# Four-layer network: attention, a recurrent layer and routed expert feed-forward blocks

A Trainium2 kernel in Tile, and a series of changes to it. Each change is traced through the code, then its result is given.

The kernel walks 16 attention units for each of layers 0, 2 and 3 (four batches times four head groups), and `ahead` issues the score jobs 24 steps before the `s2` steps that use them. PE forms scores and projections in PSUM, ScalarE exponentiates and copies, VectorE and GpSimd do elementwise work and indirect row moves, and SP loads weights. Other work, such as layer 1, the routing and the expert blocks, is written as generators in two queues, `urgent` and `tasks`; `fill` steps them beside the scores, and `need` steps them until a condition holds. PSUM is shared by tags: three banks for "f", four for "s1" (scores and "w" tiles) and one for the accumulator `acc`. Slots and semaphores follow the dependencies of the issued instructions, while SP keeps its program order.

## The inputs

The reference program's inputs, by name, type and shape:

~~~text
L0_attn_x: float32 [4, 512, 128]
L0_attn_Wq: float32 [128, 128]
L0_attn_Wk: float32 [128, 128]
L0_attn_Wv: float32 [128, 128]
L0_attn_Wo: float32 [128, 128]
L0_attn_W_down_kv: float32 [128, 32]
L0_attn_W_up_k: float32 [32, 128]
L0_attn_W_up_v: float32 [32, 128]
L0_ffn_U1: float32 [128, 32]
L0_ffn_V1: float32 [32, 512]
L0_ffn_b1: float32 [512]
L0_ffn_U2: float32 [512, 32]
L0_ffn_V2: float32 [32, 128]
L0_ffn_b2: float32 [128]
L1_attn_u: float32 [128]
L1_attn_W: float32 [384, 128]
L1_attn_b: float32 [384]
L1_attn_gamma: float32 [128]
L1_attn_beta: float32 [128]
L1_ffn_w_gate: float32 [352, 128]
L1_ffn_w_up: float32 [352, 128]
L1_ffn_w_down: float32 [128, 352]
L2_attn_basis_q: float32 [32, 128]
L2_attn_phase_q: float32 [128, 32]
L2_attn_amp_q: float32 [128, 32]
L2_attn_basis_k: float32 [32, 128]
L2_attn_phase_k: float32 [128, 32]
L2_attn_amp_k: float32 [128, 32]
L2_attn_basis_v: float32 [32, 128]
L2_attn_phase_v: float32 [128, 32]
L2_attn_amp_v: float32 [128, 32]
L2_attn_basis_o: float32 [32, 128]
L2_attn_phase_o: float32 [128, 32]
L2_attn_amp_o: float32 [128, 32]
L2_ffn_router_w: float32 [128, 32]
L2_ffn_w_gate: float32 [32, 128, 96]
L2_ffn_w_up: float32 [32, 128, 96]
L2_ffn_w_down: float32 [32, 96, 128]
L2_ffn_sh_gate: float32 [128, 256]
L2_ffn_sh_up: float32 [128, 256]
L2_ffn_sh_down: float32 [256, 128]
L2_ffn_sh_gate_w: float32 [128, 1]
L3_attn_wq: float32 [128, 128]
L3_attn_bq: float32 [128]
L3_attn_wk: float32 [128, 128]
L3_attn_bk: float32 [128]
L3_attn_wv: float32 [128, 128]
L3_attn_bv: float32 [128]
L3_attn_wo: float32 [128, 128]
L3_attn_bo: float32 [128]
L3_attn_rot_cos: float32 [512, 4]
L3_attn_rot_sin: float32 [512, 4]
L3_ffn_Wg: float32 [128, 16]
L3_ffn_W1: float32 [16, 128, 256]
L3_ffn_b1: float32 [16, 256]
L3_ffn_W11: float32 [16, 128, 256]
L3_ffn_b11: float32 [16, 256]
L3_ffn_W2: float32 [16, 256, 128]
L3_ffn_b2: float32 [16, 128]
L3_ffn_Ws1: float32 [128, 512]
L3_ffn_bs1: float32 [512]
L3_ffn_Ws11: float32 [128, 512]
L3_ffn_bs11: float32 [512]
L3_ffn_Ws2: float32 [512, 128]
L3_ffn_bs2: float32 [128]
~~~

## The kernel

This version passes the check below. Parts that the changes do not touch are left out, as marked.

~~~python
import math
from collections import deque
from contextlib import ExitStack
import numpy as np
import concourse.bass as bass
import concourse.tile as tile
from concourse import mybir
from concourse.masks import make_identity
from concourse._compat import with_exitstack
F32 = mybir.dt.float32
FR = mybir.dt.float32r
BF = mybir.dt.bfloat16
I32 = mybir.dt.int32
U32 = mybir.dt.uint32
AF = mybir.ActivationFunctionType
ALU = mybir.AluOpType
AX = mybir.AxisListType
PSUM = bass.MemoryType.PSUM
DRAM = bass.MemoryType.DRAM
B, T, D = 4, 512, 128
H, HD = 16, 8
NC = 4
NT = B * T // 128
VW = 12
EPS = 1e-5
CLAMP = 1e4
MAGIC = 12582912.0
DECAY = 1e-4
GELU_C = 0.044715
SCALE0 = 1.0 / (float(np.sqrt(np.float32(D))) + 1e-8)
SCORE_LIMIT = 5e3
RESIDUAL_LIMIT = 2e-11
MOE = {2: dict(E=32, K=4, N=96, W=320), 3: dict(E=16, K=2, N=48, W=772)}
LEAD = 6
WAIT = 1e9
RATE = {0: 1.5, 2: 8, 3: 8}
COST = {'l1': 0.7, 'route': 0.5, 'moe2': 0.9, 'moe3': 1.0, 'sh3': 2.0}
PS_BUFS = {"f": 3, "s1": 4, "av": 1}
TM = {"w": "s1", "s2": "s1"}
def build(tc, A, out, layers, strict, ok):
    nc = tc.nc
    V, S, G, PE, SP = nc.vector, nc.scalar, nc.gpsimd, nc.tensor, nc.sync
    tag_ = "S" if strict else ""
    ctx = ExitStack()
    def open_pool(stack, name, bufs=1, **kw):
        return stack.enter_context(tc.tile_pool(name=name + tag_, bufs=bufs, **kw))
    const = open_pool(ctx, "const")
    psum = open_pool(ctx, "psum", space=PSUM)
    dram = open_pool(ctx, "dram", space=DRAM)
    work = open_pool(ctx, "work", 2)
    pools = {"late": ExitStack()}
    ctx.enter_context(pools["late"])
    pools["p1"] = ExitStack()
    pools["p0"] = ExitStack()
    p1 = None if strict else open_pool(pools["p1"], "p1", reuse_waits="tile")
    p0 = open_pool(pools["p0"], "p0", reuse_waits="tile")
    late = None
    cnt = [0]
    def sb(shape, dt, tag, bufs=2, pool=None):
        cnt[0] += 1
        return (pool or work).tile(list(shape), dt, tag=tag, name=f"{tag}_{cnt[0]}{tag_}", bufs=bufs)
    def cst(shape, dt, nm, pool=None):
        return (pool or const).tile(list(shape), dt, tag=nm, name=nm + tag_)
    def ps(tag="f"):
        cnt[0] += 1
        return psum.tile([128, 512], F32, tag=TM.get(tag,tag), name=f"{tag}_{cnt[0]}{tag_}", bufs=PS_BUFS[TM.get(tag,tag)])
    def load(name, pool=None, dt=F32, eng=None):
        t = cst(A[name].shape, dt, f"w_{name}", pool)
        (eng or SP).dma_start(t, A[name])
        return t
    def blk(ap, c):
        return ap[:, c * 128 : (c + 1) * 128]
    def permuted(ap):
        return ap.rearrange("p (i k j) -> p k j i", i=32, k=4, j=4)
    def kji(ap):
        return ap.rearrange("p (k j i) -> p k j i", k=4, j=4)
    def cd(ap):
        return ap.rearrange("p (c d) -> p c d", c=NC)
    def rows(j):
        return slice(32 * j, 32 * j + 32)
    def drain(g):
        for _ in g:
            pass
    x = [sb([128, NC, D], F32, f"x{b}", 1) for b in range(B)]
    def load_x(b):
        src = A["x"][b].rearrange("(i k j) d -> j i k d", i=32, k=4, j=4)
        for j in range(4):
            (SP, S)[j % 2].dma_start(x[b][rows(j)], src[j])
# ... lines 89 to 99 left out
    if 0 in layers:
# ... lines 101 to 107 left out
        kadd = load("c_kadd", p0, eng=S)
        dec = load("c_decay", p0) if not strict else None
    mrow = load("c_mrow", eng=S)
    for b in range(1, B):
        load_x(b)
    xn, xT, qts, done = {}, {}, {}, set()
    def layernorm(src, dst):
        st = sb([128, NC, 6], F32, "ln_st")
# ... lines 116 to 127 left out
    def transpose4(src, tag="f"):
        p = ps(tag)
        for c in range(NC):
            PE.transpose(blk(p, c), src[:, c, :], ident)
        return p
    def norm_T(b, natural):
        xn[b] = sb([128, NC, D], F32, f"xn{b}", 1)
        layernorm(x[b], xn[b])
        yield
        p = transpose4(xn[b], "w" if natural else "f")
        xT[b] = sb([128, T], F32, f"xT{b}", 1)
        if natural:
            S.activation(permuted(xT[b]), kji(p), AF.Copy)
        else:
            S.activation(xT[b], p, AF.Copy)
        yield
    def split(dst_h, dst_l, p, scale=1.0):
        S.activation(dst_h, p, AF.Copy, scale=scale)
        V.scalar_tensor_tensor(dst_l, p, scale, dst_h.bitcast(F32), ALU.mult, ALU.subtract)
    if 0 in layers:
        drain(norm_T(0, True))
    idv = ident.rearrange("p (g j d) -> p g j d", g=4, j=4)
    def selector(nm, blocks):
        t = cst([128, 4, 4, 4, 8], FR, nm)
        V.memset(t.bitcast(F32), 0.0)
        for k in blocks:
            V.tensor_copy(t[:, :, :, k, :], idv)
        return t.rearrange("p g j k d -> p g (j k d)")
    selq_h = selector("selq_h", (0, 2))
    selq_l = selector("selq_l", (1,))
    selk_h = selector("selk_h", (0, 1))
    selk_l = selector("selk_l", (2,))
    def static(nm, n, shape, dt, init=None):
        r = []
        for i in range(n):
            t = cst(shape, dt, f"{nm}{i}")
            G.memset(t.bitcast(F32) if dt == FR else t, 0.0)
            if init is not None:
                init(t)
            r.append(t)
        return r
    rings = {
        "vaug": static("vaug", 2, [128, NC, H, VW], F32, lambda t: G.memset(t[:, :, :, 8:9], 1.0)),
# ... lines 171 to 175 left out
    acc = psum.tile([128, 512], F32, tag="av", name="av" + tag_, bufs=1)
    V.memset(acc, 0.0)
    def ring(k):
        turn[k] += 1
        return rings[k][turn[k] % len(rings[k])]
    class Unit:
        pass
    def v_dense(b, wv_):
        va = ring("vaug")
        p = ps("w")
        for c in range(NC):
            PE.matmul(blk(p, c), lhsT=blk(xT[b], c), rhs=wv_, start=True, stop=True)
        V.tensor_copy(va[:, :, :, 0:8], p.rearrange("p (c h d) -> p c h d", c=4, d=8))
        return va
    def pack(u):
        L, g, st = u.layer, u.g, u.batch
        if L == 3:
            qa, ka = st["Q"], st["K"]
            gs = slice(g * 128, (g + 1) * 128)
            u.q = lambda r, c: qa[r, c, gs]
            u.kall = lambda r: ka[r, :, gs]
            u.qall = qa[:, :, gs]
            return
        a = st["A"]
        qp = sb([128, T], FR, "qp")
        p = ps("w")
        PE.matmul(p, lhsT=selq_h[:, g, :], rhs=a[:, 0, :], start=True, stop=False)
        PE.matmul(p, lhsT=selq_l[:, g, :], rhs=a[:, 1, :], start=False, stop=True)
        S.copy(qp, p)
        kp = sb([128, T], FR, "kp")
        p = ps("w")
        PE.matmul(p, lhsT=selk_h[:, g, :], rhs=a[:, 2, :], start=True, stop=False)
        PE.matmul(p, lhsT=selk_l[:, g, :], rhs=a[:, 3, :], start=False, stop=True)
        if L == 0:
            V.tensor_tensor(kp, p, kadd, ALU.add)
        else:
            S.activation(kp, p, AF.Identity, bias=mrow)
        u.q = lambda r, c: blk(qp[r], c)
        u.kall = lambda r: kp[r]
        u.qall = qp
    def s1(u, c, j):
        if c == 0 and j == 0:
            u.mx = sb([128, NC, 4], F32, "mx", 3)
# ... lines 219 to 230 left out
    def maxima(u):
# ... lines 232 to 238 left out
        E = V if u.layer else G
# ... lines 240 to 260 left out
        else:
# ... lines 262 to 270 left out
            u.q2 = lambda kc: q2
    def s2(u, kc, j):
        if j == 0:
            u.e = getattr(u, "e", {})
# ... lines 275 to 287 left out
    def s2_diag(u, kc):
        p = ps("s2")
        for j in range(4):
            PE.transpose(blk(p, j), u.sdm[kc][:, j, :], ident)
        S.activation(u.e[kc][:, :, kc * 128 : (kc + 1) * 128], p.rearrange("p (j n) -> p j n", j=4), AF.Exp)
    def av(u, kc, half):
        n = slice(256 * half, 256 * half + 256)
        for j in range(4):
            PE.matmul(acc[32 * j : 32 * j + VW, n], lhsT=u.batch["V"][:, kc, 4 * u.g + j, :], rhs=u.e[kc][:, j, n],
                      start=(kc == 0 and half == 0), stop=(kc == NC - 1 and half == 1))
    def normalize(u):
        os = sb([128, 16, 32], F32, "os", 1)
        V.transpose(os.rearrange("p n r -> p (n r)"), acc)
        rec = sb([128, 16, 1], F32, "rec")
        V.reciprocal(rec, os[:, :, 8:9])
        if u.g == 0:
            u.batch["on"] = sb([128, 16, 32], F32, "on", 1)
        V.tensor_tensor(u.batch["on"][:, :, 8 * u.g : 8 * u.g + 8], os[:, :, 0:8], rec.to_broadcast([128, 16, 8]), ALU.mult)
    def heads_out(u):
        oT = sb([128, T], F32, "oT", 1)
        V.transpose(oT, u.batch["on"].rearrange("p n r -> p (n r)"))
        return oT
    def add_out(b, oT, wo):
        p = ps("w")
        for c in range(NC):
            PE.matmul(blk(p, c), lhsT=blk(oT, c), rhs=wo, start=True, stop=True)
        ao = sb([128, NC, D], F32, "ao", 1)
        S.copy(ao, cd(p))
        G.tensor_tensor(x[b], ao, x[b], ALU.add)
# ... lines 317 to 342 left out
    def ffn0(b):
        p = ps()
        PE.matmul(p[:32], lhsT=u1, rhs=xT[b], start=True, stop=True)
        pt = sb([128, T], F32, "kv", 1, p0)[:33]
        G.memset(pt[32:33], 1.0)
        S.copy(pt[:32], p[:32])
        yield
        q = ps()
        for c in range(4):
            p = ps()
            PE.matmul(p, lhsT=blk(v1, c), rhs=pt, start=True, stop=True)
            h = sb([128, T], F32, "f_h", 2, p0)
            S.activation(h, p, AF.Square)
            V.scalar_tensor_tensor(h, h, 1.0 / GELU_C, p, ALU.add, ALU.mult)
            S.activation(h, h, AF.Tanh, scale=GELU_C * math.sqrt(2.0 / math.pi))
            V.scalar_tensor_tensor(h, h, 1.0, p, ALU.add, ALU.mult)
            PE.matmul(q[:32], lhsT=u2[:, c, :], rhs=h, start=(c == 0), stop=(c == 3))
            yield
        qts[b] = sb([33, T], F32, "f_q", 1, p0)
        G.memset(qts[b][32:33], 1.0)
        V.tensor_copy(kji(qts[b][:32]), permuted(q[:32]))
        yield
# ... lines 365 to 380 left out
    def dense0_scaled(b, st):
        bb = sb([128, 4, 384], FR, "B", 1, p0)
        p = ps("w")
        PE.matmul(p, lhsT=w0q, rhs=xT[b], start=True, stop=True)
        for v in range(2):
            w = slice(128 * (1 - v), 128 * (1 - v) + 384)
            t = sb([128, 384], F32, "qv", 1, p0)
            V.scalar_tensor_tensor(t, p[:, w], SCALE0, facs[:, v, w], ALU.mult, ALU.mult)
            S.activation(bb[:, 2 * v, :], t, AF.Copy)
            V.tensor_tensor(bb[:, 2 * v + 1, :], t, bb[:, 2 * v, :].bitcast(F32), ALU.subtract)
        st["B"] = bb
        yield
    def out0(b, oT):
        op = sb([128, T], F32, "oTp", 1, p0)
        S.activation(kji(op), permuted(oT), AF.Copy)
        p = ps("w")
        for c in range(NC):
            PE.matmul(blk(p, c), lhsT=blk(op, c), rhs=w0o, start=True, stop=False)
            PE.matmul(blk(p, c), lhsT=blk(qts[b], c), rhs=v2, start=False, stop=True)
        V.tensor_tensor(x[b], cd(p), x[b], ALU.add)
# ... lines 401 to 415 left out
    def b16(ap):
        return ap.rearrange("p (n k) -> p n k", k=16)
    def tmpq(tag):
        return sb([128, T], F32, tag, 1, p1)
    w1 = cols1 = hb1 = hu = None
    wgu, wdT = [], []
    def consts1():
        nonlocal w1, cols1, hb1, hu
        w1 = load("w1", p1)
        cols1 = w1[:, 384:390]
        hb1 = cst([128, 3], F32, "hb1", p1)
        V.tensor_scalar(hb1, cols1[:, 0:3], 0.5, None, ALU.mult)
        hu = cst([128, 1], F32, "hu", p1)
        V.tensor_scalar(hu, cols1[:, 5:6], 0.5, None, ALU.mult)
    if 1 in layers and not strict:
        consts1()
    def weights1():
        for nm in ("w_gate", "w_up"):
            wT = cst([128, 352], F32, f"l1_{nm}", p1)
            for i in range(3):
                P = min(128, 352 - 128 * i)
# ... lines 437 to 452 left out
        for i in range(3):
            P = min(128, 352 - 128 * i)
# ... lines 455 to 459 left out
    def norm1(b):
        xn[b] = sb([128, NC, D], F32, f"xn{b}", 1)
        layernorm(x[b], xn[b])
        yield
# ... lines 464 to 484 left out
    def add_states(b, s):
        yT = sb([128, T], F32, "l1h", 1, p1)
        S.activation(kji(yT), permuted(s), AF.Copy)
        yield
        p = ps()
        for c in range(NC):
            PE.transpose(blk(p, c), blk(yT, c), ident)
        V.tensor_tensor(x[b], cd(p), x[b], ALU.add)
        yield
    def ffn1(b):
# ... lines 495 to 502 left out
        for c in range(NC):
# ... lines 504 to 516 left out
            for i in range(3):
                P = min(128, 352 - 128 * i)
# ... lines 519 to 523 left out
            for i in range(3):
                P = min(128, 352 - 128 * i)
# ... lines 526 to 528 left out
    def layer1(b):
        yield from norm1(b)
        both = [recurrence1(b), ffn1(b)]
        while both:
            for g in list(both):
                if next(g, both) is both:
                    both.remove(g)
                yield
# ... lines 537 to 645 left out
    R = {}
    def open_late():
        nonlocal late
        pools["p0"].close()
        pools["p1"].close()
        if late is None:
            late = open_pool(pools["late"], "late", reuse_waits="tile")
    def slot_buffers(L):
        n = MOE[L]["N"]
        xs = dram.tile([n * 128, D], F32, tag=f"xs{L}", name=f"xs{L}{tag_}")
        ys = dram.tile([n * 128, D], F32, tag=f"ys{L}", name=f"ys{L}{tag_}")
        xv = xs.rearrange("(p r) d -> p r d", p=128)
        for i in range(0, n, 16):
            SP.dma_start(xv[:, i : i + 16, :], zero.unsqueeze(1).to_broadcast([128, 16, 128]))
        R[L] = dict(xs=xs, ys=ys)
    def route_tables():
        R["iota"] = cst([128, 128], F32, "iota", late)
        SP.dma_start(R["iota"], A["c_iota"].partition_broadcast(128))
        t = load("c_tri", late, dt=BF)
        R["tri"] = [t[:, i, :] for i in range(3)]
    def top_start(L):
        r, m = R[L], MOE[L]
        E, K = m["E"], m["K"]
        r["lgs"] = sb([128, NT, 32], F32, "r_lgs", 1, late)[:, :, :E]
        r["mx"] = sb([128, NT, 8], F32, f"r_mx{L}", 1, late)
        r["ix"] = sb([128, NT, 8], U32, "r_ix", 1, late)
        r["ixf"] = sb([128, NT, 8], F32, "r_ixf", 1, late)
        r["oh"] = sb([128, 4, NT, 32], BF, "r_oh", 1, late)[:, :K, :, :E]
        r["mask"] = sb([128, NT, 32], BF, "r_mask", 1, late)[:, :, :E]
    def top(L, b, wr):
        r, m = R[L], MOE[L]
        E, K = m["E"], m["K"]
# ... lines 678 to 696 left out
    def route(L, full):
# ... lines 698 to 743 left out
        yield
        if full is not None:
            for k in range(K):
                tmp = sb([128, T], F32, "m_h", 2, late).rearrange("p (t e) -> p t e", t=NT)[:, :, :E]
                V.tensor_tensor(tmp, oh[:, k], gt[:, :, k : k + 1].to_broadcast([128, NT, E]), ALU.mult)
                if k == 0:
                    V.tensor_copy(full[:, :, :E], tmp)
                else:
                    V.tensor_tensor(full[:, :, :E], full[:, :, :E], tmp, ALU.add)
                yield
    def scatter(L):
# ... lines 755 to 757 left out
        for t in range(NT):
            for k in range(MOE[L]["K"]):
                i = G.indirect_dma_start(out=r["xs"][:, :], out_offset=bass.IndirectOffsetOnAxis(ap=r["sl"][:, t, k : k + 1], axis=0),
                                         in_=xn[t // NC][:, t % NC, :], in_offset=None).ins
                if not first:
                    tc.declare_no_dep(i, group=grp, reason="every token and choice has a row of its own")
                tc.add_to_no_dep_group(grp, i)
                first = False
                yield 1.05
    def combine(L, b):
        r, K = R[L], MOE[L]["K"]
        for c in range(NC):
            t = NC * b + c
            yr = sb([128, 4, D], F32, "xg", 4, late)
            for k in range(K):
                G.indirect_dma_start(out=yr[:, k, :], out_offset=None, in_=r["ys"][:, :],
                                     in_offset=bass.IndirectOffsetOnAxis(ap=r["sl"][:, t, k : k + 1], axis=0))
                yield 1.05
            for k in range(K):
                V.scalar_tensor_tensor(x[b][:, c, :], yr[:, k, :], r["gt"][:, t, k : k + 1], x[b][:, c, :], ALU.mult, ALU.add)
    def slot_rows(ap, n0):
        return ap[n0 * 128 : (n0 + 4) * 128, :].rearrange("(n p) d -> p n d", p=128)
    def experts(L, n0, k):
        W = MOE[L]["W"]
        we = sb([128, 1544], F32, "we", 2, late)
        for i in range(k):
            e = SP.value_load(R[L]["eid"][0:1, n0 + i : n0 + i + 1], min_val=0, max_val=MOE[L]["E"] - 1)
            SP.dma_start(we[:, W * i : W * i + W], A[f"L{L}_moe"][bass.ds(e, 1)].rearrange("o p w -> (o p) w"))
        return [we[:, W * i : W * i + W] for i in range(k)]
    def moe_in(L, n0):
        xg = sb([128, 4, D], F32, "xg", 4, late)
        S.dma_start(xg, slot_rows(R[L]["xs"], n0))
        return xg
    def moe_T(xg):
        p = ps()
        for n in range(4):
            PE.transpose(blk(p, n), xg[:, n, :], ident)
        xgT = sb([128, 4, D], F32, "xgT", 2, late)
        S.copy(xgT, cd(p))
        return xgT
    def moe2():
        N = MOE[2]["N"]
        wnxt = None
        xgs = deque(moe_in(2, n) for n in (0, 4, 8))
        for n0 in range(0, N, 4):
            wes = wnxt or experts(2, n0, 4)
            wnxt = experts(2, n0 + 4, 4) if n0 + 4 < N else None
            if n0 + 12 < N:
                xgs.append(moe_in(2, n0 + 12))
            xgT = moe_T(xgs.popleft())
            yield
            pg = ps()
            for n in range(4):
                PE.matmul(blk(pg, n)[:96], lhsT=wes[n][:, 0:96], rhs=xgT[:, n, :], start=True, stop=True)
            th = sb([128, T], F32, "m_h", 2, late)
            S.activation(th[:96], pg[:96], AF.Tanh, scale=0.5)
            V.scalar_tensor_tensor(th[:96], th[:96], 1.0, pg[:96], ALU.add, ALU.mult)
            yield
            pu = ps()
            for n in range(4):
                PE.matmul(blk(pu, n)[:96], lhsT=wes[n][:, 96:192], rhs=xgT[:, n, :], start=True, stop=True)
            V.scalar_tensor_tensor(th[:96], th[:96], 0.5, pu[:96], ALU.mult, ALU.mult)
            yield
            py = ps()
            for n in range(4):
                PE.matmul(blk(py, n), lhsT=blk(th, n)[:96], rhs=wes[n][:96, 192:320], start=True, stop=True)
            yo = sb([128, 4, D], F32, "yo", 2, late)
            S.copy(yo, cd(py))
            S.dma_start(slot_rows(R[2]["ys"], n0), yo)
            yield
    def moe3():
        N = MOE[3]["N"]
        wnxt = None
        xgs = deque(moe_in(3, n) for n in (0, 4, 8))
        for n0 in range(0, N, 4):
            if n0 + 12 < N:
                xgs.append(moe_in(3, n0 + 12))
            xgT = moe_T(xgs.popleft())
            yield
            yo = sb([128, 4, D], F32, "yo", 2, late)
            for n in range(4):
                if n % 2 == 0:
                    wes = wnxt or experts(3, n0 + n, 2)
                    wnxt = experts(3, n0 + n + 2, 2) if n0 + n + 2 < N else None
                we = wes[n % 2]
                pg = ps()
                for c in range(4):
                    PE.matmul(blk(pg, c), lhsT=blk(we, c), rhs=xgT[:, n, :], start=True, stop=True)
                m3 = sb([128, T], F32, "m_h", 2, late)
                th = m3[:, 0:256].rearrange("p (c d) -> p c d", c=2)
                gb = m3[:, 256:512].rearrange("p (c d) -> p c d", c=2)
                for c in range(2):
                    S.activation(gb[:, c, :], blk(pg, c), AF.Identity, bias=we[:, 768 + c : 769 + c])
                S.activation(th, gb, AF.Tanh, scale=0.5)
                V.scalar_tensor_tensor(gb, th, 1.0, gb, ALU.add, ALU.mult)
                for c in range(2):
                    V.scalar_tensor_tensor(th[:, c, :], blk(pg, 2 + c), we[:, 770 + c : 771 + c], gb[:, c, :], ALU.add, ALU.mult)
                yield
                py = ps()
                for c in range(2):
                    PE.matmul(py[:, :128], lhsT=th[:, c, :], rhs=we[:, 512 + c * 128 : 640 + c * 128], start=(c == 0), stop=(c == 1))
                S.activation(yo[:, n, :], py[:, :128], AF.Copy, scale=0.5)
                yield
            S.dma_start(slot_rows(R[3]["ys"], n0), yo)
    w2 = {}
    def weights2():
        halfpi = cst([128, 1], F32, "halfpi")
        V.memset(halfpi, math.pi / 2)
        raw = sb([128, 5 * T], F32, "l1f", 1, p1)
        SP.dma_start(raw[:32, : 12 * 128], A["L2_holo"])
        c1 = 6.28125
        c2 = float(np.float32(np.floor((2 * math.pi - c1) * 2**21) / 2**21))
        c3 = 2 * math.pi - c1 - c2
        yield
        for i, nm in enumerate("qkvo"):
            ph, am, ba = (raw[:32, (3 * i + k) * 128 : (3 * i + k + 1) * 128] for k in range(3))
            n, r = tmpq("q_y")[:32, :128], tmpq("q_c")[:32, :128]
            V.tensor_scalar(n, ph, 1.0 / (2.0 * math.pi), MAGIC, ALU.mult, ALU.add)
            V.tensor_scalar(n, n, MAGIC, None, ALU.subtract)
            V.scalar_tensor_tensor(r, n, -c1, ph, ALU.mult, ALU.add)
            V.scalar_tensor_tensor(r, n, -c2, r, ALU.mult, ALU.add)
            V.scalar_tensor_tensor(r, n, -c3, r, ALU.mult, ALU.add)
            V.scalar_tensor_tensor(ph, r, -1.0, r, ALU.mult, ALU.max)
            yield
            S.activation(ph, ph, AF.Sin, scale=-1.0, bias=halfpi[:32])
            V.tensor_tensor(ph, ph, am, ALU.mult)
            p = ps()
            PE.matmul(p[:, :128], lhsT=ba, rhs=ph, start=True, stop=True)
            w2[nm] = cst([128, 128], F32, f"l2_{nm}")
            V.tensor_copy(w2[nm], p[:, :128])
            yield
    def prep2(b):
        yield from norm_T(b, False)
        done.add(("prep", 2, b))
    def dense2(b, st):
        a = sb([128, 4, T], FR, "A", 1)
        for i, (w, sc) in enumerate(((w2["q"], 8.0**-0.5), (w2["k"], 1.0))):
            p = ps("w")
            PE.matmul(p, lhsT=w, rhs=xT[b], start=True, stop=True)
            split(a[:, 2 * i, :], a[:, 2 * i + 1, :], p, sc)
            yield
        st["V"] = v_dense(b, w2["v"])
        st["A"] = a
        yield
    def out2(b, oT):
        add_out(b, oT, w2["o"])
    def late2():
# ... lines 905 to 911 left out
        for b in range(B):
            yield from paced(top(2, b, rw), COST['route'])
        yield from paced(route(2, None), COST['route'])
        sc = scatter(2)
        p = ps()
        for t in range(NT):
            PE.matmul(p[:, t : t + 1], lhsT=blk(xT[t // NC], t % NC), rhs=sgw, start=True, stop=True)
        sg = sb([128, NT], F32, "sg", 1, late)
        S.activation(sg, p[:, :NT], AF.Tanh, scale=0.5)
        V.tensor_scalar(sg, sg, 0.25, 0.25, ALU.mult, ALU.add)
        for b in range(B):
            hs = []
            for c in range(2):
                pg = ps()
                PE.matmul(pg, lhsT=blk(shg, c), rhs=xT[b], start=True, stop=True)
                h = sb([128, T], F32, "hs", 2, late)
                hs.append(h)
                S.activation(h, pg, AF.Tanh, scale=0.5)
                V.scalar_tensor_tensor(h, h, 1.0, pg, ALU.add, ALU.mult)
                pu = ps()
                PE.matmul(pu, lhsT=blk(shu, c), rhs=xT[b], start=True, stop=True)
                V.tensor_tensor(h, h, pu, ALU.mult)
                next(sc, None)
                yield
            p = ps()
# ... lines 937 to 939 left out
            for c in range(NC):
                t = NC * b + c
                V.scalar_tensor_tensor(x[b][:, c, :], blk(p, c), sg[:, t : t + 1], x[b][:, c, :], ALU.mult, ALU.add)
            next(sc, None)
            next(sc, None)
            yield
        yield from sc
        yield from paced(moe2(), COST['moe2'])
        if 3 in layers:
            yield from weights3()
        for b in range(B):
            while ("att", 2, b) not in done:
                yield WAIT
            yield from combine(2, b)
            if 3 in layers:
                yield from prep3(b)
    w3 = {}
    def rope_rows(rc, rs, sv, P, n):
        cb = rc[:P].unsqueeze(1).to_broadcast([P, n, 4])
        sbb = rs[:P].unsqueeze(1).to_broadcast([P, n, 4])
        ro = sb([128, 16, 4, 2], F32, "rope_o", 1, late)[:, :n]
        t1 = sb([128, 16, 4], F32, "rope_t", 2, late)[:, :n]
        V.tensor_tensor(ro[:P, :, :, 0], sv[:, :, :, 0], cb, ALU.mult)
        V.tensor_tensor(t1[:P], sv[:, :, :, 1], sbb, ALU.mult)
        V.tensor_tensor(ro[:P, :, :, 0], ro[:P, :, :, 0], t1[:P], ALU.subtract)
        V.tensor_tensor(ro[:P, :, :, 1], sv[:, :, :, 0], sbb, ALU.mult)
        t2 = sb([128, 16, 4], F32, "rope_t", 2, late)[:, :n]
        V.tensor_tensor(t2[:P], sv[:, :, :, 1], cb, ALU.mult)
        V.tensor_tensor(ro[:P, :, :, 1], ro[:P, :, :, 1], t2[:P], ALU.add)
        return ro[:P].rearrange("p n e two -> p n (e two)")
    def weights3():
        w = sb([128, 2084], F32, "w_late", 1, late)
        SP.dma_start(w, A["L3_w"])
        w3["v"], w3["o"], w3["co"], w3["bs1"], w3["bs11"], w3["g"] = (w[:, i : i + n] for i, n in ((256, 128), (384, 128), (512, 4), (516, 4), (520, 4), (524, 16)))
        w3["s1"], w3["s11"] = w[:, 540:1052], w[:, 1052:1564]
        w3["s2"] = w[:, 1564:2076].rearrange("p (c d) -> p c d", c=4)
        rc, rs = w[:, 2076:2080], w[:, 2080:2084]
        for i, n in enumerate(("L3_attn_rot_cos", "L3_attn_rot_sin")):
            SP.dma_start(w[:, 2076 + 4 * i : 2080 + 4 * i], A[n][T - 1 : T].rearrange("o d -> (o d)").partition_broadcast(128))
        br = load("L3_attn_bqk", late)
        w3["bv"] = load("L3_bv", late)
        w3["b2x"] = load("L3_b2x", late)
        indf = sb([128, T], F32, "m_h", 2, late)
        SP.dma_start(indf[:64], A["c_ind3"])
        w3["ind"] = cst([64, T], FR, "ind3", late)
        V.tensor_copy(w3["ind"], indf[:64])
        yield
        for i, n in enumerate("qk"):
            rep = cst([128, 16, 4, 8], F32, f"l3rep_{n}", late)
            G.memset(rep, 0.0)
            rf = rope_rows(rc, rs, blk(w, i).rearrange("p (n e two) -> p n e two", n=16, two=2), 128, 16)
            for k in range(3):
                V.tensor_copy(rep[:, :, k, :], rf)
            yield
            bw = cst([64, 4, 4, 4, 8], FR, f"l3b_{n}", late)
            G.memset(bw.bitcast(F32), 0.0)
            rf = rope_rows(rc, rs, br[:, i].rearrange("p n (e two) -> p n e two", two=2), 4, 4)
            hi, lo = (sb([4, 4, 8], FR, f"rope_b{s}", 1, late) for s in "hl")
            V.tensor_copy(hi, rf)
            V.tensor_tensor(lo, rf, hi.bitcast(F32), ALU.subtract)
            for part, off in ((hi, 0), (lo, 32)):
                for k in range(3):
                    V.tensor_copy(bw[off : off + 4, :, :, k, :], part.bitcast(F32).unsqueeze(2).to_broadcast([4, 4, 4, 8]))
            w3[n] = (rep.rearrange("p c k d -> p c (k d)"), bw.rearrange("p k j r d -> p k (j r d)"))
            yield
    def prep3(b):
        yield from norm_T(b, False)
        done.add(("prep", 3, b))
    def dense3(b, st):
        xTn = sb([128, T], F32, "xTn", 1, late)
        S.activation(permuted(xTn), kji(xT[b]), AF.Copy)
        xv = xTn.rearrange("p (g j i) -> p g j i", g=4, j=4)
        qa = sb([128, NC, T], FR, "A", 1) if b % 2 else sb([128, NC, T], FR, "Q3", 1, late)
        ka = sb([128, NC, T], FR, "K3", 2, late)
        yield
        co = w3["co"]
        for (w, bw), ac, bc, bias, dst in ((w3["q"], co[:, 0:1], co[:, 1:2], None, qa), (w3["k"], co[:, 2:3], co[:, 3:4], mrow, ka)):
            for kc in range(NC):
                p = ps("w")
                pv = p.rearrange("p (g c i) -> p c g i", g=4, c=4)
                PE.matmul(p, lhsT=bw[:, kc, :], rhs=w3["ind"], start=True, stop=False)
                for cj in range(4):
                    for j in range(4):
                        PE.matmul(pv[rows(j), cj], lhsT=w[:, 4 * kc + cj, :], rhs=xv[:, :, j, :], start=False, stop=(cj == 3))
                hb = dst[:, kc, :]
                if bias is None:
                    S.activation(hb, p, AF.Copy, scale=bc)
                else:
                    S.activation(hb, p, AF.Identity, scale=bc, bias=bias)
                V.scalar_tensor_tensor(hb, p, ac, hb.bitcast(F32), ALU.mult, ALU.add)
                yield
        va = ring("vaug")
        p = ps("w")
        wvv = w3["v"].rearrange("p (k c d) -> p c k d", k=4, c=4)
        for h in range(H):
            for cj in range(4):
                PE.matmul(p[rows(cj), h * 32 : h * 32 + 32], lhsT=xTn[:, 32 * h : 32 * h + 32], rhs=wvv[:, cj], start=True, stop=True)
        V.tensor_tensor(va[:, :, :, 0:8], p.rearrange("p (h k d) -> p k h d", h=16, k=4),
                        w3["bv"].unsqueeze(2).to_broadcast([128, 4, H, 8]), ALU.add)
        st["Q"], st["K"], st["V"] = qa, ka, va
        yield
    def out3(b, oT):
        add_out(b, oT, w3["o"])
    def shared3(b):
        g = R[3]["full"]
        p = ps()
        E = MOE[3]["E"] + 2
# ... lines 1047 to 1051 left out
        for half in range(2):
            hs = []
            for c in (2 * half, 2 * half + 1):
                pg = ps()
                PE.matmul(pg, lhsT=blk(w3["s1"], c), rhs=xT[b], start=True, stop=True)
                gb = sb([128, T], F32, "s_gb", 1, late)
                S.activation(gb, pg, AF.Identity, bias=w3["bs1"][:, c : c + 1])
                h = sb([128, T], F32, "hs", 2, late)
                hs.append(h)
                S.activation(h, gb, AF.Tanh, scale=0.5)
                V.scalar_tensor_tensor(h, h, 1.0, gb, ALU.add, ALU.mult)
                pu = ps()
                PE.matmul(pu, lhsT=blk(w3["s11"], c), rhs=xT[b], start=True, stop=True)
                V.scalar_tensor_tensor(h, pu, w3["bs11"][:, c : c + 1], h, ALU.add, ALU.mult)
                yield
            p = ps()
            for c in range(NC):
                for k in range(2):
                    PE.matmul(blk(p, c), lhsT=blk(hs[k], c), rhs=w3["s2"][:, 2 * half + k, :], start=(k == 0), stop=(k == 1 and half == 1))
                if half == 0:
                    PE.matmul(blk(p, c), lhsT=blk(gT, c)[:E], rhs=w3["b2x"], start=False, stop=True)
            V.tensor_tensor(x[b], cd(p), x[b], ALU.add)
            yield
    def late3():
        top_start(3)
        for b in range(B):
            yield from paced(top(3, b, w3["g"]), COST['route'])
        full = R[3]["full"] = sb([128, NT, MOE[3]["E"] + 2], F32, "gfull", 1, late)
        V.memset(full, 1.0)
        V.tensor_scalar(w3["s2"], w3["s2"], 0.5, None, ALU.mult)
        yield from paced(route(3, full), COST['route'])
        yield from scatter(3)
        for b in range(B):
            yield from paced(shared3(b), COST['sh3'])
        yield from paced(moe3(), COST['moe3'])
        for b in range(B):
            while ("att", 3, b) not in done:
                yield WAIT
            yield from combine(3, b)
            done.add(("moe", 3, b))
    def store(b):
        dst = out[b].rearrange("(i k j) d -> j i k d", i=32, k=4, j=4)
        for j in range(4):
            SP.dma_start(dst[j], x[b][rows(j)])
    urgent, tasks = deque(), deque()
    credit = [0.0]
    def step(q):
        try:
            return next(q[0]) or 1.0
        except StopIteration:
            q.popleft()
            return 0.0
    def fill(us):
        if urgent:
            step(urgent)
        credit[0] = min(credit[0] + us, 2 * us)
        while credit[0] > 0 and tasks:
            cost = step(tasks)
            if cost == WAIT:
                break
            credit[0] -= cost
    def need(cond, what):
        while not cond():
            assert urgent or tasks, what
            step(urgent or tasks)
    dense = {0: dense0, 2: dense2, 3: dense3}
    outs = {0: out0, 2: out2, 3: out3}
    def paced(g, us):
        for c in g:
            yield c or us
    def post(L, b):
        if L == 0:
            if 1 in layers:
                yield from paced(layer1(b), COST['l1'])
            if 2 in layers:
                yield from prep2(b)
            if b == B - 1:
                open_late()
                tasks.append(begin_late())
        else:
            done.add(("att", L, b))
    def begin_late():
        if 2 in layers or 3 in layers:
            route_tables()
        if 2 in layers:
            yield from late2()
        elif 3 in layers:
            yield from weights3()
            for b in range(B):
                yield from prep3(b)
        if 3 in layers:
            yield from late3()
    units = []
    for L in (0, 2, 3):
        if L in layers and not (strict and L == 0):
            for b in range(B):
                st = {}
                for g in range(4):
                    u = Unit()
                    u.layer, u.b, u.g, u.batch = L, b, g, st
                    units.append(u)
    n = len(units)
    jobs = [(u, c, j) for u in units for c in range(NC) for j in range(4)]
    at = [0]
    def start_dense(i):
        u = units[i]
        if u.layer:
            need(lambda: ("prep", u.layer, u.b) in done, f"prep {u.layer} {u.b}")
        urgent.append(dense[u.layer](u.b, u.batch))
    def begin(i):
        u = units[i]
        if i == 0:
            start_dense(0)
        need(lambda: "V" in u.batch, f"dense {u.layer} {u.b}")
        pack(u)
        early = u.layer == 3
        if u.g == (2 if early else 3):
            k = i + (2 if early else 1)
            if k < n and (early or units[k].layer != 3):
                start_dense(k)
        if i + 1 < n and units[i + 1].layer == 3 and u.layer != 3:
            start_dense(i + 1)
    def ahead():
        if at[0] < len(jobs):
            u, c, j = jobs[at[0]]
            i = at[0] // 16
            if at[0] == 0:
                begin(0)
            s1(u, c, j)
            at[0] += 1
            if at[0] % 16 == 8 and i + 1 < n:
                begin(i + 1)
            if at[0] % 16 == 0:
                if u.layer == 0 and u.g == 0:
                    if u.b == 0:
                        urgent.append(dense0_scaled(0, u.batch))
                    need(lambda: "B" in u.batch, f"scaled {u.b}")
                maxima(u)
                if u.layer == 0 and u.g == 3 and u.b + 1 < B:
                    urgent.append(dense0_scaled(u.b + 1, units[i + 1].batch))
    for L in (2, 3):
        if L in layers:
            slot_buffers(L)
    if 0 not in layers:
        if 1 in layers:
            tasks.append(weights1())
        if 2 in layers:
            tasks.append(weights2())
        for b in range(B):
            tasks.append(post(0, b))
        if 2 not in layers:
            need(lambda: late is not None, "")
    elif strict:
        cdec = cst([128, NC, T], F32, "cdec", p0)
# ... lines 1206 to 1208 left out
        pools["p0"].close()
        p1 = open_pool(pools["p1"], "p1", reuse_waits="tile")
        if 1 in layers:
            consts1()
# ... lines 1213 to 1218 left out
        open_late()
        tasks.append(begin_late())
    else:
        tasks.append(bound0())
        if 1 in layers:
            tasks.append(weights1())
        if 2 in layers:
            tasks.append(weights2())
    last = None
    def finish(u):
        normalize(u)
        if u.g == 3:
            need(lambda: u.layer or u.b in qts, f"ffn0 {u.b}")
            outs[u.layer](u.b, heads_out(u))
            if u.layer == 0:
                tasks.append(post(0, u.b))
            else:
                done.add(("att", u.layer, u.b))
    if units:
        for _ in range(16):
            ahead()
        behind = 4 * LEAD - 16
        for i, u in enumerate(units):
            if u.g == 0 and u.layer == 0:
                urgent.append(ffn0(u.b))
                if u.b + 1 < B:
                    urgent.append(norm_T(u.b + 1, True))
            for q in range(NC):
                for j in range(4):
                    s2(u, q, j)
                    ahead()
                    if behind:
                        ahead()
                        behind -= 1
                    if j == 2 and u.layer == 0:
                        s2_diag(u, q)
                    if j % 2 and last:
                        av(*last, j // 2)
                    if j % 2:
                        fill(RATE[u.layer])
                if last and last[1] == NC - 1:
                    finish(last[0])
                last = (u, q)
        av(*last, 0)
        av(*last, 1)
        finish(u)
    need(lambda: not tasks, "")
    open_late()
    for b in range(B):
        store(b)
    ctx.close()
def tile_model(tc, A, out, layers=(0, 1, 2, 3), force=False):
    nc = tc.nc
    with tc.manual_schedule(engines={mybir.EngineType.SP}), tc.tile_pool(name="flag", bufs=1) as pool:
        ok = pool.tile([128, B + 1], F32, name="ok")
        nc.vector.memset(ok, 1.0)
        build(tc, A, out, layers, False, ok)
        with tc.tile_pool(name="flagp", bufs=1, space=PSUM) as pp:
            ones = pool.tile([128, 1], F32, name="ones")
            nc.vector.memset(ones, 1.0)
            p = pp.tile([1, B + 1], F32, name="okp")
            nc.tensor.matmul(p, lhsT=ones, rhs=ok, start=True, stop=True)
            s = pool.tile([1, 1], F32, name="oks")
            nc.vector.tensor_reduce(s, p, AX.X, ALU.add)
            f = pool.tile([1, 1], I32, name="okf")
            nc.vector.tensor_scalar(s, s, 128.0 * (B + 1) - 0.5 if not force else 1e9, None, ALU.is_lt)
            nc.vector.tensor_copy(f, s)
        rv = nc.values_load(f[0:1, 0:1], min_val=0, max_val=1)
        with tc.If(rv > 0):
            build(tc, A, out, layers, True, ok)
def _arrays(inputs):
# ... lines 1290 to 1360 left out
    a["c_ind3"] = ind.reshape(64, 512)
    return {k: np.ascontiguousarray(v) for k, v in a.items()}
def kernel(**inputs):
    import concourse.bacc as bacc
    from concourse.bass_utils import run_bass_kernel_spmd
    nc = bacc.Bacc("TRN2", target_bir_lowering=False, num_devices=1)
    arrays = _arrays(inputs)
    aps = {k: nc.dram_tensor(f"in_{k}_dram", v.shape, mybir.dt.from_np(v.dtype), kind="ExternalInput").ap() for k, v in arrays.items()}
    out = nc.dram_tensor("out_0_dram", (B, T, D), F32, kind="ExternalOutput").ap()
    with tile.TileContext(nc, schedule_with_timeline_sim=True) as tc:
        tile_model(tc, aps, out)
    r = run_bass_kernel_spmd(nc, [{f"in_{k}_dram": v for k, v in arrays.items()}], core_ids=[0])
    return r.results[0]["out_0_dram"]
~~~

## The check

Each version is built for the chip and then run in the instruction-level simulator with its race detector on. The run must end, and the outputs must be finite and agree with the reference within bounds. A version can fail by a data race (a PSUM bank conflict among them), a semaphore race, a deadlock, NaN or inf, wrong values, a read of memory that it has not written, or a refusal by the build. The simulator fills memory that was never written with NaN and refuses most reads of bytes that still belong to an earlier tile. Tile gives a tile its slot at its first write; tiles of one tag take their slots in the order in which the code first writes them, while other ready work may be reordered; a deadlock over slots is found when the kernel is built.

## Change 1, to the kernel above

This one passes the check and is taken as given; a later change starts from it.

~~~diff
--- before.py
+++ after.py
@@ -1151,6 +1151,8 @@
                     u.layer, u.b, u.g, u.batch = L, b, g, st
                     units.append(u)
     n = len(units)
+    def first3():
+        return next(u for u in units if u.layer == 3).batch
     jobs = [(u, c, j) for u in units for c in range(NC) for j in range(4)]
     at = [0]
     def start_dense(i):
~~~

## Change 2, on top of change 1

~~~diff
--- before.py
+++ after.py
@@ -33,7 +33,7 @@
 MOE = {2: dict(E=32, K=4, N=96, W=320), 3: dict(E=16, K=2, N=48, W=772)}
 LEAD = 6
 WAIT = 1e9
-RATE = {0: 1.5, 2: 8, 3: 8}
+RATE = {0: 2, 2: 8, 3: 8}
 COST = {'l1': 0.7, 'route': 0.5, 'moe2': 0.9, 'moe3': 1.0, 'sh3': 2.0}
 PS_BUFS = {"f": 3, "s1": 4, "av": 1}
 TM = {"w": "s1", "s2": "s1"}
@@ -953,6 +953,10 @@
             yield from combine(2, b)
             if 3 in layers:
                 yield from prep3(b)
+                if b == 0:
+                    while ("att", 2, B - 2) not in done:
+                        yield WAIT
+                    yield from dense3(0, first3())
     w3 = {}
     def rope_rows(rc, rs, sv, P, n):
         cb = rc[:P].unsqueeze(1).to_broadcast([P, n, 4])
@@ -1006,6 +1010,7 @@
         yield from norm_T(b, False)
         done.add(("prep", 3, b))
     def dense3(b, st):
+        tag = "w" if b else "f"
         xTn = sb([128, T], F32, "xTn", 1, late)
         S.activation(permuted(xTn), kji(xT[b]), AF.Copy)
         xv = xTn.rearrange("p (g j i) -> p g j i", g=4, j=4)
@@ -1015,7 +1020,7 @@
         co = w3["co"]
         for (w, bw), ac, bc, bias, dst in ((w3["q"], co[:, 0:1], co[:, 1:2], None, qa), (w3["k"], co[:, 2:3], co[:, 3:4], mrow, ka)):
             for kc in range(NC):
-                p = ps("w")
+                p = ps(tag)
                 pv = p.rearrange("p (g c i) -> p c g i", g=4, c=4)
                 PE.matmul(p, lhsT=bw[:, kc, :], rhs=w3["ind"], start=True, stop=False)
                 for cj in range(4):
@@ -1029,7 +1034,7 @@
                 V.scalar_tensor_tensor(hb, p, ac, hb.bitcast(F32), ALU.mult, ALU.add)
                 yield
         va = ring("vaug")
-        p = ps("w")
+        p = ps(tag)
         wvv = w3["v"].rearrange("p (k c d) -> p c k d", k=4, c=4)
         for h in range(H):
             for cj in range(4):
@@ -1139,6 +1144,8 @@
             yield from weights3()
             for b in range(B):
                 yield from prep3(b)
+                if b == 0:
+                    yield from dense3(0, first3())
         if 3 in layers:
             yield from late3()
     units = []
@@ -1162,7 +1169,7 @@
         urgent.append(dense[u.layer](u.b, u.batch))
     def begin(i):
         u = units[i]
-        if i == 0:
+        if i == 0 and u.layer != 3:
             start_dense(0)
         need(lambda: "V" in u.batch, f"dense {u.layer} {u.b}")
         pack(u)
@@ -1171,8 +1178,6 @@
             k = i + (2 if early else 1)
             if k < n and (early or units[k].layer != 3):
                 start_dense(k)
-        if i + 1 < n and units[i + 1].layer == 3 and u.layer != 3:
-            start_dense(i + 1)
     def ahead():
         if at[0] < len(jobs):
             u, c, j = jobs[at[0]]
~~~

The change issues `dense3` for batch 0 from the background tasks after `prep3(0)`, in PSUM tag "f", instead of from `begin`, and sets layer 0's `RATE` to 2. Two things are to be checked: whether the `vaug` slot taken by that `dense3` has no `av` read still to be issued, and whether `need` in `begin` always reaches "V" without spinning on `WAIT`.

`static("vaug", 2, ...)` makes two tiles and `ring` hands them out in turn. `dense2` for batches 2 and 3 makes the last two layer 2 calls, and `dense3(0, first3())` first passes `while ("att", 2, B - 2) not in done:`. `finish` adds that entry after batch 2's last `av`, at the end of `q` = 0 of unit 28, whose `begin` has already required batch 3's "V". Batch 3 therefore owns the other tile, and every `av` on batch 2's tile stands before the new write.

Units 16 to 31 are layer 2, and unit 32 is the first of layer 3. `ahead` leads `s2` by 24 jobs, so `begin(32)`, at job 504, falls on `s2` step 480, while `finish` of unit 27 falls on step 452. The waits for `("att", 2, 0)` and `("att", 2, 2)` are met by then, so `need` steps `tasks` through to `st["V"]`. Each "f" tile of this `dense3` is read by instructions issued before the next `yield`, which free its slot. `RATE` changes how many task steps `fill` runs, and no `need` condition reads it.

Verdict: it passes the check.

Result: the version passed the check.

## Change 3, on top of change 2

~~~diff
--- before.py
+++ after.py
@@ -33,7 +33,7 @@
 MOE = {2: dict(E=32, K=4, N=96, W=320), 3: dict(E=16, K=2, N=48, W=772)}
 LEAD = 6
 WAIT = 1e9
-RATE = {0: 2, 2: 8, 3: 8}
+RATE = {0: 3, 2: 6, 3: 6}
 COST = {'l1': 0.7, 'route': 0.5, 'moe2': 0.9, 'moe3': 1.0, 'sh3': 2.0}
 PS_BUFS = {"f": 3, "s1": 4, "av": 1}
 TM = {"w": "s1", "s2": "s1"}
@@ -797,49 +797,61 @@
         return xgT
     def moe2():
         N = MOE[2]["N"]
-        wnxt = None
         xgs = deque(moe_in(2, n) for n in (0, 4, 8))
+        wes = deque([experts(2, 0, 4)])
+        nxt = moe_T(xgs.popleft())
+        yield
         for n0 in range(0, N, 4):
-            wes = wnxt or experts(2, n0, 4)
-            wnxt = experts(2, n0 + 4, 4) if n0 + 4 < N else None
+            if n0 + 4 < N:
+                wes.append(experts(2, n0 + 4, 4))
             if n0 + 12 < N:
                 xgs.append(moe_in(2, n0 + 12))
-            xgT = moe_T(xgs.popleft())
-            yield
+            we, xgT = wes.popleft(), nxt
             pg = ps()
             for n in range(4):
-                PE.matmul(blk(pg, n)[:96], lhsT=wes[n][:, 0:96], rhs=xgT[:, n, :], start=True, stop=True)
+                PE.matmul(blk(pg, n)[:96], lhsT=we[n][:, 0:96], rhs=xgT[:, n, :], start=True, stop=True)
             th = sb([128, T], F32, "m_h", 2, late)
             S.activation(th[:96], pg[:96], AF.Tanh, scale=0.5)
             V.scalar_tensor_tensor(th[:96], th[:96], 1.0, pg[:96], ALU.add, ALU.mult)
             yield
             pu = ps()
             for n in range(4):
-                PE.matmul(blk(pu, n)[:96], lhsT=wes[n][:, 96:192], rhs=xgT[:, n, :], start=True, stop=True)
+                PE.matmul(blk(pu, n)[:96], lhsT=we[n][:, 96:192], rhs=xgT[:, n, :], start=True, stop=True)
             V.scalar_tensor_tensor(th[:96], th[:96], 0.5, pu[:96], ALU.mult, ALU.mult)
             yield
+            if xgs:
+                nxt = moe_T(xgs.popleft())
+                yield
             py = ps()
             for n in range(4):
-                PE.matmul(blk(py, n), lhsT=blk(th, n)[:96], rhs=wes[n][:96, 192:320], start=True, stop=True)
+                PE.matmul(blk(py, n), lhsT=blk(th, n)[:96], rhs=we[n][:96, 192:320], start=True, stop=True)
             yo = sb([128, 4, D], F32, "yo", 2, late)
             S.copy(yo, cd(py))
             S.dma_start(slot_rows(R[2]["ys"], n0), yo)
             yield
     def moe3():
         N = MOE[3]["N"]
-        wnxt = None
         xgs = deque(moe_in(3, n) for n in (0, 4, 8))
+        wes = deque(experts(3, 0, 2))
+        nxt = moe_T(xgs.popleft())
+        yield
+        late_y = None
+        def down(n, we, th, yo):
+            py = ps()
+            for c in range(2):
+                PE.matmul(py[:, :128], lhsT=th[:, c, :], rhs=we[:, 512 + c * 128 : 640 + c * 128], start=(c == 0), stop=(c == 1))
+            S.activation(yo[:, n % 4, :], py[:, :128], AF.Copy, scale=0.5)
+            if n % 4 == 3:
+                S.dma_start(slot_rows(R[3]["ys"], n - 3), yo)
         for n0 in range(0, N, 4):
             if n0 + 12 < N:
                 xgs.append(moe_in(3, n0 + 12))
-            xgT = moe_T(xgs.popleft())
-            yield
+            xgT = nxt
             yo = sb([128, 4, D], F32, "yo", 2, late)
             for n in range(4):
-                if n % 2 == 0:
-                    wes = wnxt or experts(3, n0 + n, 2)
-                    wnxt = experts(3, n0 + n + 2, 2) if n0 + n + 2 < N else None
-                we = wes[n % 2]
+                if n % 2 == 0 and n0 + n + 2 < N:
+                    wes.extend(experts(3, n0 + n + 2, 2))
+                we = wes.popleft()
                 pg = ps()
                 for c in range(4):
                     PE.matmul(blk(pg, c), lhsT=blk(we, c), rhs=xgT[:, n, :], start=True, stop=True)
@@ -853,12 +865,15 @@
                 for c in range(2):
                     V.scalar_tensor_tensor(th[:, c, :], blk(pg, 2 + c), we[:, 770 + c : 771 + c], gb[:, c, :], ALU.add, ALU.mult)
                 yield
-                py = ps()
-                for c in range(2):
-                    PE.matmul(py[:, :128], lhsT=th[:, c, :], rhs=we[:, 512 + c * 128 : 640 + c * 128], start=(c == 0), stop=(c == 1))
-                S.activation(yo[:, n, :], py[:, :128], AF.Copy, scale=0.5)
-                yield
-            S.dma_start(slot_rows(R[3]["ys"], n0), yo)
+                if n == 2 and xgs:
+                    nxt = moe_T(xgs.popleft())
+                    yield
+                if late_y:
+                    down(*late_y)
+                    yield
+                late_y = (n0 + n, we, th, yo)
+        down(*late_y)
+        yield
     w2 = {}
     def weights2():
         halfpi = cst([128, 1], F32, "halfpi")
@@ -1169,7 +1184,7 @@
         urgent.append(dense[u.layer](u.b, u.batch))
     def begin(i):
         u = units[i]
-        if i == 0 and u.layer != 3:
+        if i == 0:
             start_dense(0)
         need(lambda: "V" in u.batch, f"dense {u.layer} {u.b}")
         pack(u)
@@ -1178,6 +1193,8 @@
             k = i + (2 if early else 1)
             if k < n and (early or units[k].layer != 3):
                 start_dense(k)
+        if i + 1 < n and units[i + 1].layer == 3 and u.layer != 3:
+            start_dense(i + 1)
     def ahead():
         if at[0] < len(jobs):
             u, c, j = jobs[at[0]]
~~~

The change software-pipelines `moe2` and `moe3`, alters `RATE`, and restores both `start_dense` triggers in `begin` while `late2` and `begin_late` keep their `dense3(0, first3())`. Two things are to be checked: whether `dense3` is issued only once for the first layer 3 batch, and whether each `vaug` slot that `ring` hands out has no `av` read still to be issued.

`finish` of unit 27 adds `("att", 2, 2)` at `s2` step 452, and `late2` then runs `dense3(0, first3())`. `begin(31)`, at step 464, reaches the restored `start_dense(i + 1)`, which appends another `dense3` for the same batch to `urgent`. It is issued twice.

`ring` alternates two `vaug` tiles: batch 3 of layer 2 has one, the first `dense3` takes batch 2's, the second takes batch 3's. `fill` steps `urgent` once per two `s2` steps, so the tenth step, the second "V" write, falls on step 482. The `av` reads of units 30 and 31, and half of unit 29's last, come later and wait for it.

`Q3` has one slot. Unit 32, packed at step 480, still has to read the first `Q3`, so the second's products stay in PSUM, fill the three "f" slots, and the "V" write waits. The waiting `av` keep their `u.e` tiles; later exponentials have no slot, and their scores keep the four "s1" banks. Unit 32's scores get none, so the first `Q3` stays held. The circle is closed at build time, before the overwritten values could spoil a result.

Verdict: it deadlocks.

Result: the version deadlocked.

~~~text
DeadlockException: Deadlock detected!
Tile xTn_2813_11825 (needed by I-11826, InstActivation from kernel.py::1030) is waiting for a slot of tag 'xTn' of pool 'late' (bufs=1); all of that tag's slots are held by xTn_2665_11064.
Tile Q3_2666_11066 (needed by I-11131, InstActivation from kernel.py::1046) is waiting for a slot of tag 'Q3' of pool 'late' (bufs=1); all of that tag's slots are held by Q3_2611_10605.
Tile f_2704_11284 (needed by I-11285, InstMatmult from kernel.py::1040) is waiting for a slot of tag 'f' of pool 'psum' (bufs=3); all of that tag's slots are held by f_2675_11113, f_2687_11189, f_2696_11232.
Tile e_2740_11555 (needed by I-11558, InstActivation from kernel.py::287) is waiting for a slot of tag 'e' of pool 'work' (bufs=2); all of that tag's slots are held by e_2717_11378, e_2728_11451.
[cut]
~~~

## Change 4, on top of change 2

~~~diff
--- before.py
+++ after.py
@@ -33,7 +33,7 @@
 MOE = {2: dict(E=32, K=4, N=96, W=320), 3: dict(E=16, K=2, N=48, W=772)}
 LEAD = 6
 WAIT = 1e9
-RATE = {0: 2, 2: 8, 3: 8}
+RATE = {0: 3, 2: 6, 3: 6}
 COST = {'l1': 0.7, 'route': 0.5, 'moe2': 0.9, 'moe3': 1.0, 'sh3': 2.0}
 PS_BUFS = {"f": 3, "s1": 4, "av": 1}
 TM = {"w": "s1", "s2": "s1"}
@@ -797,49 +797,61 @@
         return xgT
     def moe2():
         N = MOE[2]["N"]
-        wnxt = None
         xgs = deque(moe_in(2, n) for n in (0, 4, 8))
+        wes = deque([experts(2, 0, 4)])
+        nxt = moe_T(xgs.popleft())
+        yield
         for n0 in range(0, N, 4):
-            wes = wnxt or experts(2, n0, 4)
-            wnxt = experts(2, n0 + 4, 4) if n0 + 4 < N else None
+            if n0 + 4 < N:
+                wes.append(experts(2, n0 + 4, 4))
             if n0 + 12 < N:
                 xgs.append(moe_in(2, n0 + 12))
-            xgT = moe_T(xgs.popleft())
-            yield
+            we, xgT = wes.popleft(), nxt
             pg = ps()
             for n in range(4):
-                PE.matmul(blk(pg, n)[:96], lhsT=wes[n][:, 0:96], rhs=xgT[:, n, :], start=True, stop=True)
+                PE.matmul(blk(pg, n)[:96], lhsT=we[n][:, 0:96], rhs=xgT[:, n, :], start=True, stop=True)
             th = sb([128, T], F32, "m_h", 2, late)
             S.activation(th[:96], pg[:96], AF.Tanh, scale=0.5)
             V.scalar_tensor_tensor(th[:96], th[:96], 1.0, pg[:96], ALU.add, ALU.mult)
             yield
             pu = ps()
             for n in range(4):
-                PE.matmul(blk(pu, n)[:96], lhsT=wes[n][:, 96:192], rhs=xgT[:, n, :], start=True, stop=True)
+                PE.matmul(blk(pu, n)[:96], lhsT=we[n][:, 96:192], rhs=xgT[:, n, :], start=True, stop=True)
             V.scalar_tensor_tensor(th[:96], th[:96], 0.5, pu[:96], ALU.mult, ALU.mult)
             yield
+            if xgs:
+                nxt = moe_T(xgs.popleft())
+                yield
             py = ps()
             for n in range(4):
-                PE.matmul(blk(py, n), lhsT=blk(th, n)[:96], rhs=wes[n][:96, 192:320], start=True, stop=True)
+                PE.matmul(blk(py, n), lhsT=blk(th, n)[:96], rhs=we[n][:96, 192:320], start=True, stop=True)
             yo = sb([128, 4, D], F32, "yo", 2, late)
             S.copy(yo, cd(py))
             S.dma_start(slot_rows(R[2]["ys"], n0), yo)
             yield
     def moe3():
         N = MOE[3]["N"]
-        wnxt = None
         xgs = deque(moe_in(3, n) for n in (0, 4, 8))
+        wes = deque(experts(3, 0, 2))
+        nxt = moe_T(xgs.popleft())
+        yield
+        late_y = None
+        def down(n, we, th, yo):
+            py = ps()
+            for c in range(2):
+                PE.matmul(py[:, :128], lhsT=th[:, c, :], rhs=we[:, 512 + c * 128 : 640 + c * 128], start=(c == 0), stop=(c == 1))
+            S.activation(yo[:, n % 4, :], py[:, :128], AF.Copy, scale=0.5)
+            if n % 4 == 3:
+                S.dma_start(slot_rows(R[3]["ys"], n - 3), yo)
         for n0 in range(0, N, 4):
             if n0 + 12 < N:
                 xgs.append(moe_in(3, n0 + 12))
-            xgT = moe_T(xgs.popleft())
-            yield
+            xgT = nxt
             yo = sb([128, 4, D], F32, "yo", 2, late)
             for n in range(4):
-                if n % 2 == 0:
-                    wes = wnxt or experts(3, n0 + n, 2)
-                    wnxt = experts(3, n0 + n + 2, 2) if n0 + n + 2 < N else None
-                we = wes[n % 2]
+                if n % 2 == 0 and n0 + n + 2 < N:
+                    wes.extend(experts(3, n0 + n + 2, 2))
+                we = wes.popleft()
                 pg = ps()
                 for c in range(4):
                     PE.matmul(blk(pg, c), lhsT=blk(we, c), rhs=xgT[:, n, :], start=True, stop=True)
@@ -853,12 +865,15 @@
                 for c in range(2):
                     V.scalar_tensor_tensor(th[:, c, :], blk(pg, 2 + c), we[:, 770 + c : 771 + c], gb[:, c, :], ALU.add, ALU.mult)
                 yield
-                py = ps()
-                for c in range(2):
-                    PE.matmul(py[:, :128], lhsT=th[:, c, :], rhs=we[:, 512 + c * 128 : 640 + c * 128], start=(c == 0), stop=(c == 1))
-                S.activation(yo[:, n, :], py[:, :128], AF.Copy, scale=0.5)
-                yield
-            S.dma_start(slot_rows(R[3]["ys"], n0), yo)
+                if n == 2 and xgs:
+                    nxt = moe_T(xgs.popleft())
+                    yield
+                if late_y:
+                    down(*late_y)
+                    yield
+                late_y = (n0 + n, we, th, yo)
+        down(*late_y)
+        yield
     w2 = {}
     def weights2():
         halfpi = cst([128, 1], F32, "halfpi")
~~~

The change software-pipelines `moe2` and `moe3`, transposing the next rows early and deferring `moe3`'s down projection by one expert, and alters `RATE`. Two things are to be checked: whether the "we" load issued on SP ahead of `down` can wait for its slot without a cycle, and whether two "m_h" slots hold both the deferred `th` and the current one.

In `moe3` a "we" tile holds two experts, and the tag has 2 slots. At an even expert e the load for e + 2 goes out on SP and needs the slot of experts e - 2 and e - 1. Its last reader is `down` for e - 1, issued later in pass e, so the load waits. That `down` needs its finished `th`, weights loaded long before, and an "f" tile. Ahead of it in "f" stand `pg` of e, whose weights were loaded two passes earlier, and at `n == 2` the tile of `moe_T`, whose rows come through `S.dma_start`. None of these needs the waiting load, so `down` runs and frees the slot.

"m_h" also has 2 slots. Expert e writes `m3` while `th` of e - 1 waits for `down`: two live tiles. `down` of e - 1 is issued at the end of pass e, before pass e + 1 writes the tile that takes its slot. `begin_late` runs `late2` before `late3`, so `moe2` has ended its use of the tag. In `moe2` itself, `py` stands before the load that reuses its "we" slot. `RATE` changes how many task steps `fill` runs, and no `need` condition reads it.

Verdict: it passes the check.

Result: the version passed the check.

## Change 5, to the kernel above

~~~diff
--- before.py
+++ after.py
@@ -797,30 +797,34 @@
         return xgT
     def moe2():
         N = MOE[2]["N"]
-        wnxt = None
         xgs = deque(moe_in(2, n) for n in (0, 4, 8))
+        wes = deque([experts(2, 0, 4)])
+        nxt = moe_T(xgs.popleft())
+        yield
         for n0 in range(0, N, 4):
-            wes = wnxt or experts(2, n0, 4)
-            wnxt = experts(2, n0 + 4, 4) if n0 + 4 < N else None
+            if n0 + 4 < N:
+                wes.append(experts(2, n0 + 4, 4))
             if n0 + 12 < N:
                 xgs.append(moe_in(2, n0 + 12))
-            xgT = moe_T(xgs.popleft())
-            yield
+            we, xgT = wes.popleft(), nxt
             pg = ps()
             for n in range(4):
-                PE.matmul(blk(pg, n)[:96], lhsT=wes[n][:, 0:96], rhs=xgT[:, n, :], start=True, stop=True)
+                PE.matmul(blk(pg, n)[:96], lhsT=we[n][:, 0:96], rhs=xgT[:, n, :], start=True, stop=True)
             th = sb([128, T], F32, "m_h", 2, late)
             S.activation(th[:96], pg[:96], AF.Tanh, scale=0.5)
             V.scalar_tensor_tensor(th[:96], th[:96], 1.0, pg[:96], ALU.add, ALU.mult)
             yield
             pu = ps()
             for n in range(4):
-                PE.matmul(blk(pu, n)[:96], lhsT=wes[n][:, 96:192], rhs=xgT[:, n, :], start=True, stop=True)
+                PE.matmul(blk(pu, n)[:96], lhsT=we[n][:, 96:192], rhs=xgT[:, n, :], start=True, stop=True)
             V.scalar_tensor_tensor(th[:96], th[:96], 0.5, pu[:96], ALU.mult, ALU.mult)
             yield
+            if xgs:
+                nxt = moe_T(xgs.popleft())
+                yield
             py = ps()
             for n in range(4):
-                PE.matmul(blk(py, n), lhsT=blk(th, n)[:96], rhs=wes[n][:96, 192:320], start=True, stop=True)
+                PE.matmul(blk(py, n), lhsT=blk(th, n)[:96], rhs=we[n][:96, 192:320], start=True, stop=True)
             yo = sb([128, 4, D], F32, "yo", 2, late)
             S.copy(yo, cd(py))
             S.dma_start(slot_rows(R[2]["ys"], n0), yo)
~~~

The change software-pipelines `moe2`, transposing the next group's rows before the current down projection and keeping loaded experts in a deque. Two things are to be checked: whether `wes` and `nxt` always pair the experts and rows of the same `n0`, through the last group, and whether the two slots each of "we" and "xgT" are freed by work issued before the tile that reuses them.

Before the loop `wes` holds group 0, `nxt` is the transpose of group 0, and `xgs` holds groups 4 and 8. Pass `n0` appends the experts of `n0 + 4` and the rows of `n0 + 12`, then takes `wes.popleft()`, which is group `n0`, with `nxt`, also `n0`. After `pu` it pops `xgs`, whose head is `n0 + 4`, into `nxt`. With N = 96 the rows end at pass 80 and the experts at pass 88. Pass 88 transposes group 92, and pass 92 finds `xgs` empty. All 24 groups pair.

"we" has 2 slots. The load of `n0 + 4` takes the slot of `n0 - 4`, whose last reads are the `py` matmuls of the pass before. "xgT" has 2 slots as well. The transpose of `n0 + 4` takes the slot of `n0 - 4`, read last by `pg` and `pu` of that same earlier pass; group `n0` keeps the other. "xg" has 4 slots, and the rows of `n0 + 12` replace those of `n0 - 4`, already transposed. Every reused slot is freed by instructions issued earlier.

Verdict: it passes the check.

Result: the version passed the check.
